# A change to a kernel

A Trainium2 kernel in raw Bass. Each change is traced through the code before it is run; then its result is given, and at the end why.

## The inputs

The reference program's inputs, by name, type and shape:

~~~text
x: float32 [12500, 32]
src: int32 [400000]
dst: int32 [400000]
edge_attr_10: float32 [400000, 10]
edge_attr_3: float32 [400000, 3]
edge_attr_32: float32 [400000, 32]
edge_weight: float32 [400000]
L1_gnn_u: float32 [1, 4]
L1_gnn_m1_g1: float32 [64]
L1_gnn_m1_b1: float32 [64]
L1_gnn_m1_w1: float32 [64, 64]
L1_gnn_m1_c1: float32 [64]
L1_gnn_m1_g2: float32 [64]
L1_gnn_m1_b2: float32 [64]
L1_gnn_m1_w2: float32 [64, 64]
L1_gnn_m1_c2: float32 [64]
L1_gnn_m1_g3: float32 [64]
L1_gnn_m1_b3: float32 [64]
L1_gnn_m1_w3: float32 [64, 64]
L1_gnn_m1_c3: float32 [64]
L1_gnn_m2_g1: float32 [96]
L1_gnn_m2_b1: float32 [96]
L1_gnn_m2_w1: float32 [96, 96]
L1_gnn_m2_c1: float32 [96]
L1_gnn_m2_g2: float32 [96]
L1_gnn_m2_b2: float32 [96]
L1_gnn_m2_w2: float32 [96, 96]
L1_gnn_m2_c2: float32 [96]
L1_gnn_m2_g3: float32 [96]
L1_gnn_m2_b3: float32 [96]
L1_gnn_m2_w3: float32 [96, 32]
L1_gnn_m2_c3: float32 [32]
L2_gnn_w: float32 [4, 32, 32]
L2_gnn_fc_w: float32 [1, 64]
L2_gnn_fc_b: float32 [1]
L2_gnn_bias: float32 [32]
L3_gnn_fc1_w1: float32 [10, 16]
L3_gnn_fc1_w2: float32 [16, 512]
L3_gnn_fc2_w1: float32 [10, 16]
L3_gnn_fc2_w2: float32 [16, 384]
~~~

## The kernel

This version passes the check below. Parts that the changes do not touch are left out, as marked.

~~~python
from contextlib import ExitStack
import numpy as np
import concourse.bass as bass
from concourse import mybir
P = 128
T = 5
SLOTS = 5
N, E, F = 12500, 400000, 32
NB = -(-N // P)
NP = NB * P
GROUPS = E // (P * T)
ITERS = GROUPS // SLOTS
COLS = E // P
# ... lines 14 to 21 left out
AX = mybir.AxisListType
# ... lines 23 to 41 left out
def rep(ap, axis, n):
    a = ap.unsqueeze(axis)
    shape = list(a.shape)
    shape[axis] = n
    return a.broadcast_to(shape)
def cut(ap, **sizes):
    return ap.rearrange("p (t w) -> p t w", **sizes)
# ... lines 49 to 65 left out
RAMP_BANK = 4
# ... lines 67 to 87 left out
    before = further + GROUPS - 1
# ... lines 89 to 91 left out
    before = further + g
# ... lines 93 to 106 left out
    before = further + g
# ... lines 108 to 110 left out
            mm = nc.tensor.matmul(m["ps"][7][:, 0:width], hot[:, t * P:(t + 1) * P], rows[:, t, :],
                                  start=t == 0, stop=t == T - 1)
# ... lines 113 to 171 left out
                link(nc.vector.tensor_copy(before, m["ps"][5][0:GC, c:c + 1]))
# ... lines 173 to 194 left out
                nc.tensor.transpose(m["ps"][c][0:GC, 0:P], m["least"][:, cols], m["ident"][:, :])
                mm = nc.tensor.transpose(m["ps"][c][0:GC, P:2 * P], m["most"][:, cols], m["ident"][:, :])
            mm.then_inc(s["turned"], 1)
            pe.wait_ge(s["counted"], ONE + 1)
            nc.tensor.matmul(m["ps"][5][0:GC, 0:SLOTS], m["before"][0:GC, 0:GC], m["wide"][0:GC, :], start=True, stop=True)
            nc.tensor.matmul(m["ps"][6][0:GC, 0:SLOTS], m["ones"][0:GC, 0:GC], m["wide"][0:GC, :],
                             start=True, stop=True).then_inc(s["prefixed"], 1)
# ... lines 202 to 217 left out
                mm = nc.tensor.transpose(m["ps"][k][0:width, (i % 4) * P:(i % 4 + 1) * P], m["keys"][:, i * P:i * P + width],
                                         m["ident"][:, :])
        mm.then_inc(s["turned"], 1)
def turn_keys_act(nc, act, m, s, cols):
    whole_tiles, banks = full_rows(cols)
# ... lines 223 to 233 left out
    whole_tiles, banks = full_rows(cols)
# ... lines 235 to 240 left out
def stage_keys(nc, m, s):
    with nc.Block() as block:
        @block.sync
        def _(sp):
# ... lines 245 to 250 left out
            turn_keys_sp(sp, m, s, COLS, m["dst_rows"])
            sp.wait_ge(s["stored"], 32)
        @block.vector
        def _(dve):
# ... lines 255 to 261 left out
            link(nc.vector.tensor_tensor(keys, keys, rep(m["firsts"][:, :], 2, T), ALU.subtract))
# ... lines 263 to 266 left out
        def _(pe):
            pe.wait_ge(s["keyed"], ONE + 1)
            turn_keys_pe(nc, m, s, COLS)
        @block.scalar
        def _(act):
            turn_keys_act(nc, act, m, s, COLS)
def stage_setup(nc, m, s):
    with nc.Block() as block:
        @block.sync
        def _(sp):
            sp.dma_start(m["src_int"][:, :], m["src"]).then_inc(s["loaded"], 16)
            sp.dma_start(m["x"][:, :], m["x_in"]).then_inc(s["x_loaded"], 16)
            sp.wait_ge(s["x_loaded"], 16)
            with sp.Fori(0, ITERS) as i:
                for j in range(SLOTS):
                    sp.wait_ge(s["attr_used"][j], ONE + i)
                    sp.dma_start(m["attr"][j][:, :], m["edge_attr"][:, bass.ds((SLOTS * i + j) * T * F, T * F)]
                                 ).then_inc(s["attr_in"][j], 16)
        @block.scalar
        def _(act):
            with act.Fori(0, ITERS) as i:
                for j in range(SLOTS):
                    act.wait_ge(s["attr_in"][j], 16 * (i + 1))
                    act.wait_ge(s["attr_used"][j], ONE + i)
                    nc.scalar.square(m["attr_square"][j][:, :], m["attr"][j][:, :]).then_inc(s["squared"], 1)
        @block.gpsimd
        def _(pool):
            nc.gpsimd.iota(m["ramp"][:, :], [[1, P]], base=0, channel_multiplier=0,
                           allow_small_or_imprecise_dtypes=True).then_inc(s["iota"], 1)
            nc.gpsimd.iota(m["starts"][:, :], [[P, NB]], base=0, channel_multiplier=0,
                           allow_small_or_imprecise_dtypes=True).then_inc(s["iota"], 1)
            nc.gpsimd.iota(m["part"][:, :], [[0, 1]], base=0, channel_multiplier=1,
                           allow_small_or_imprecise_dtypes=True).then_inc(s["iota"], 1)
        @block.vector
        def _(dve):
            link = Chain(dve, s["step"])
            nc.vector.memset(m["ones"][:, :], 1.0)
            nc.vector.memset(m["zero_row"][:, :], 0.0)
            nc.vector.memset(m["zeros"][:, :], 0.0).then_inc(s["zero"], 1)
            dve.wait_ge(s["iota"], ONE + 3)
            nc.vector.tensor_scalar(m["ident"][:, :], m["ramp"][:, :], m["part"][:, :], None, ALU.is_equal)
            nc.vector.tensor_scalar(m["before"][:, :], m["ramp"][:, :], m["part"][:, :], None, ALU.is_gt)
            dve.wait_ge(s["loaded"], 16)
            link(nc.vector.tensor_single_scalar(m["ints"][:, :], m["src_int"][:, :], P - 1, ALU.bitwise_and))
            link(nc.vector.tensor_copy(m["low"][:, :], m["ints"][:, :]))
            link(nc.vector.tensor_single_scalar(m["ints"][:, :], m["src_int"][:, :], 7, ALU.arith_shift_right))
            link(nc.vector.tensor_copy(m["high"][:, :], m["ints"][:, :]))
            link(nc.vector.tensor_copy(m["whole_src"][:, :], m["src_int"][:, :]))
            nc.vector.tensor_copy(m["ident_half"][:, :], m["ident"][:, :])
            with dve.Fori(0, ITERS) as i:
                for j in range(SLOTS):
                    dve.wait_ge(s["counted"][j], ONE + i)
                    cols = bass.ds((SLOTS * i + j) * T, T)
                    nc.vector.tensor_tensor(cut(m["hot_low"][j][:, :], t=T), rep(m["low"][:, cols], 2, P),
                                            rep(m["ramp"][:, :], 1, T), ALU.is_equal)
                    nc.vector.tensor_tensor(cut(m["hot_high"][j][:, :], t=T), rep(m["high"][:, cols], 2, NB),
                                            rep(m["ramp"][:, 0:NB], 1, T), ALU.is_equal).then_inc(s["hot"], 1)
            dve.wait_ge(s["histogram"], ONE + 1)
            nc.vector.tensor_copy(m["lane_counts"][:, :], m["ps"][3][:, 0:T * NB])
            nc.vector.tensor_reduce(m["out_deg"][:, :], m["ps"][3][:, 0:T * NB].rearrange("p (t b) -> p b t", t=T), AX.X, ALU.add)
            by_feature = lambda bank: bank[:, 0:T * F].rearrange("p (t f) -> p f t", f=F)
            nc.vector.tensor_reduce(m["attr_sum"][:, 0:F], by_feature(m["ps"][1]), AX.X, ALU.add)
            nc.vector.tensor_reduce(m["attr_sum"][:, F:2 * F], by_feature(m["ps"][2]), AX.X, ALU.add)
        @block.tensor
        def _(pe):
            pe.wait_ge(s["zero"], ONE + 1)
            for k in (1, 2):
                nc.tensor.matmul(m["ps"][k][:, 0:T * F], m["zeros"][:, :], m["zero_row"][:, 0:T * F], start=True, stop=False,
                                 skip_group_check=True)
            nc.tensor.matmul(m["ps"][3][:, 0:T * NB], m["zeros"][:, :], m["zero_row"][:, 0:T * NB], start=True, stop=False,
                             skip_group_check=True)
            with pe.Fori(0, ITERS) as i:
                for j in range(SLOTS):
                    pe.wait_ge(s["hot"], ONE + SLOTS * i + j + 1)
                    pe.sem_inc(s["going"], 1)
                    for t in range(T):
                        mm = nc.tensor.matmul(m["ps"][3][:, t * NB:(t + 1) * NB], m["hot_low"][j][:, t * P:(t + 1) * P],
                                              m["hot_high"][j][:, t * NB:(t + 1) * NB],
                                              start=False, stop=False, skip_group_check=True)
                    mm.then_inc(s["counted"][j], 1)
                    pe.wait_ge(s["squared"], ONE + SLOTS * i + j + 1)
                    nc.tensor.matmul(m["ps"][1][:, 0:T * F], m["ones"][:, :], m["attr"][j][:, :],
                                     start=False, stop=False, skip_group_check=True)
                    nc.tensor.matmul(m["ps"][2][:, 0:T * F], m["ones"][:, :], m["attr_square"][j][:, :],
                                     start=False, stop=False, skip_group_check=True).then_inc(s["attr_used"][j], 1)
            nc.tensor.matmul(m["ps"][3][:, 0:T * NB], m["zeros"][:, :], m["zero_row"][:, 0:T * NB], start=False, stop=True,
                             skip_group_check=True).then_inc(s["histogram"], 1)
COUNT_BANK = 6
RANKED = (3, 2)
RANKED_FROM = (0, RANKED[0] * ITERS)
assert sum(RANKED) == SLOTS
class Ranks:
    def __init__(self, nc, m, s, stage, look_bank, ramp):
        self.nc, self.m, self.s, self.per, self.first = nc, m, s, RANKED[stage], RANKED_FROM[stage]
        self.look, self.ramp = m["ps"][look_bank][:, 0:T * NB], ramp
# ... lines 362 to 371 left out
    def hot_dve(self, dve, i, n):
        nc, m, s = self.nc, self.m, self.s
        q, cols = self.at(i, n), self.cols(i, n)
        nc.vector.tensor_tensor(cut(m["hot_low"][n][:, :], t=T), rep(m["low"][:, cols], 2, P), rep(self.ramp(P), 1, T), ALU.is_equal)
        nc.vector.tensor_tensor(cut(m["hot_high"][n][:, :], t=T), rep(m["high"][:, cols], 2, NB), rep(self.ramp(NB), 1, T),
                                ALU.is_equal).then_inc(s["rank_split"], 1)
        dve.wait_ge(s["src_row_in"][n], 16 * (i + 1))
        for t in range(T):
            here = slice(t * P, (t + 1) * P)
            ins = nc.vector.scalar_tensor_tensor(m["equal"][n][:, here], m["src_row"][n][:, here],
                                                 m["whole_src"][:, bass.ds((self.first + q) * T + t, 1)], m["before"][:, :],
                                                 ALU.is_equal, ALU.mult)
        ins.then_inc(s["rank_hot"], 1)
    def turn_pe(self, pe, i, n):
# ... lines 386 to 390 left out
        for t in range(T):
            mm = nc.tensor.matmul(m["ps"][2 + t // 4][:, t % 4 * P:(t % 4 + 1) * P], m["hot_low"][n][:, t * P:(t + 1) * P],
# ... lines 393 to 402 left out
    def look_pe(self, pe, i, n):
# ... lines 404 to 409 left out
        for t in range(T):
            tile, wide = slice(t * P, (t + 1) * P), slice(t * NB, (t + 1) * NB)
            nc.tensor.matmul(self.look[:, wide], m["low_turned"][:, tile], m["counts"][:, wide], start=True, stop=False)
            nc.tensor.matmul(self.look[:, wide], m["equal"][n][:, tile], m["hot_high"][n][:, wide], start=False, stop=True)
        for t in range(T):
            tile, wide = slice(t * P, (t + 1) * P), slice(t * NB, (t + 1) * NB)
            mm = nc.tensor.matmul(m["ps"][COUNT_BANK][:, wide], m["hot_low"][n][:, tile], m["hot_high"][n][:, wide],
                                  start=False, stop=False, skip_group_check=True)
        mm.then_inc(s["rank_looked"], 1)
    def pick_dve(self, dve, i, n):
# ... lines 420 to 423 left out
        nc.vector.tensor_tensor(m["picked"][:, :], self.look, m["hot_high"][n][:, :], ALU.mult).then_inc(s["rank_picked"], 1)
    def place_dve(self, dve, i, n):
        nc, m, s = self.nc, self.m, self.s
        dve.wait_ge(s["rank_picked"], ONE + self.at(i, n) + 1)
        with nc.allow_low_precision(reason="one term of each sum is a whole number below 2 ** 24, the others are zero"):
            nc.vector.tensor_reduce(m["places"][:, self.cols(i, n)], cut(m["picked"][:, :], t=T), AX.X, ALU.add).then_inc(s["rank_placed"], 1)
RANK_SEMS = "rank_hot rank_split rank_low rank_turned rank_looked rank_picked rank_placed"
def stage_convolve(nc, m, s):
    W = F + 1
    x = m["x"][:, :].rearrange("p (b f) -> p b f", f=F)
    ranks = Ranks(nc, m, s, 0, 5, lambda n: m["ps"][RAMP_BANK][:, 0:n])
# ... lines 435 to 440 left out
            mm = nc.tensor.matmul(m["ps"][0][32 * q:32 * q + 2 * K16, 0:QE], m["w_hidden"][rows, :], m["emb"][j][rows, :], start=True, stop=True)
# ... lines 442 to 449 left out
    with nc.Block() as block:
# ... lines 451 to 472 left out
            link(nc.vector.tensor_copy(m["ps"][RAMP_BANK][:, 0:P], m["ramp"][:, :]))
# ... lines 474 to 515 left out
        def _(pe):
            pe.wait_ge(s["scaled_hidden"], ONE + 2)
            nc.tensor.matmul(m["ps"][COUNT_BANK][:, 0:T * NB], m["ident"][:, :], m["base"][:, :], start=True, stop=False,
                             skip_group_check=True)
# ... lines 520 to 530 left out
        def _(sp):
# ... lines 532 to 558 left out
            with sp.Fori(1, ITERS) as i:
                for j in range(SLOTS):
                    load(i, j)
                    store(i - 1, j)
                    if j < ranks.per:
                        ranks.load_sp(sp, i, j)
# ... lines 565 to 601 left out
def stage_bases(nc, m, s):
# ... lines 603 to 605 left out
    with nc.Block() as block:
# ... lines 607 to 618 left out
            link(nc.vector.tensor_copy(total, m["ps"][1][:, 0:NB]))
# ... lines 620 to 628 left out
            link(nc.vector.tensor_tensor(at, at, m["ps"][0][:, 0:NB], ALU.add))
# ... lines 630 to 634 left out
        def _(pe):
            pe.wait_ge(s["spanned"], ONE + 1)
            nc.tensor.matmul(m["ps"][0][:, 0:NB], m["before"][:, :], m["spans"][:, :], start=True, stop=True)
            nc.tensor.matmul(m["ps"][1][:, 0:NB], m["ones"][:, :], m["spans"][:, :], start=True, stop=True).then_inc(s["prefixed"], 1)
def stage_edges_first(nc, m, s):
    x = m["x"][:, :].rearrange("p (b f) -> p b f", f=F)
    tmp = m["tmp"][:, :].rearrange("p (b f) -> p b f", f=F)
    product = lambda: m["banks"][0:H, 4 * 512:4 * 512 + T * P]
    ranks = Ranks(nc, m, s, 1, 7, lambda n: m["ramp"][:, 0:n])
    with nc.Block() as block:
        @block.sync
        def _(sp):
            sp.dma_start(m["x_table"].rearrange("(b p) f -> p b f", p=P), x).then_inc(s["stored"], 16)
            for k, name in enumerate(("m1_w1", "m1_c1", "m1_g1", "m1_b1")):
                sp.dma_start(m["sb_" + name][:, :], m[name]).then_inc(s["weights"], 16)
            def load(i, j):
                g = SLOTS * i + j
                sp.wait_ge(s["turned"][j], ONE + i)
                sp.dma_start(m["index"][j][:, :], m["src"][:, bass.ds(g * T, T)]).then_inc(s["indexed"][j], 16)
                sp.dma_start(cut(m["rows"][j][:, :], t=T)[:, :, F:C2],
                             cut(m["edge_attr"][:, bass.ds(g * T * F, T * F)], t=T)).then_inc(s["attr_in"][j], 16)
            for j in range(SLOTS):
                load(0, j)
            for n in range(ranks.per):
                ranks.load_sp(sp, 0, n)
            with sp.Fori(1, ITERS) as i:
                for j in range(SLOTS):
                    load(i, j)
                    if j % 2 and j // 2 < ranks.per:
                        ranks.load_sp(sp, i, j // 2)
# ... lines 665 to 679 left out
        def _(dve):
            link = Chain(dve, s["step"])
            link(nc.vector.tensor_tensor(tmp, x, rep(m["out_deg"][:, :], 2, F), ALU.mult))
            link(nc.vector.tensor_reduce(m["sums"][:, 0:F], m["tmp"][:, :].rearrange("p (b f) -> p f b", f=F), AX.X, ALU.add))
            link(nc.vector.tensor_tensor(tmp, tmp, x, ALU.mult))
            nc.vector.tensor_reduce(m["sums"][:, F:C2], m["tmp"][:, :].rearrange("p (b f) -> p f b", f=F), AX.X,
                                    ALU.add).then_inc(s["node_sums"], 1)
            dve.wait_ge(s["totals"], ONE + 1)
            for k in range(2):
                row = m["total_row"][0:1, k * C2:(k + 1) * C2]
                nc.vector.tensor_copy(row[:, 0:F], m["ps"][0][0:1, k * F:(k + 1) * F])
                ins = nc.vector.tensor_copy(row[:, F:C2], m["attr_sum"][0:1, k * F:(k + 1) * F])
            ins.then_inc(s["rowed"], 1)
            dve.wait_ge(s["columns"], ONE + 1)
            link(nc.vector.tensor_copy(m["bn"][0:C2, 0:2], m["ps"][0][0:C2, 0:2]))
            dve.wait_ge(s["weights"], 64)
            norm_columns(nc, dve, link, s, 1, m["bn"], E, m["sb_m1_g1"][:, :], m["sb_m1_b1"][:, :], C2)
            nc.vector.tensor_scalar(m["w"][0:C2, 0:H], m["sb_m1_w1"][:, :], m["bn"][0:C2, 2:3], None, ALU.mult).then_inc(s["folded"], 1)
            dve.wait_ge(s["shifted"], ONE + 1)
            link(nc.vector.tensor_tensor(m["bias"][0:H, 0:1], m["sb_m1_c1"][:, :], m["ps"][0][0:H, 0:1], ALU.add))
            nc.vector.tensor_scalar(m["bias"][0:H, 1:2], m["bias"][0:H, 0:1], SLOPE, None, ALU.mult).then_inc(s["biased"], 1)
            def flip(i, j):
                k = j % 2
                dve.wait_ge(s["turned"][j], ONE + i + 1)
                dve.wait_ge(s["multiplied"], ONE + (SLOTS * i + max(j - 1, 0)))
                nc.vector.tensor_copy(m["flipped"][k][:, 0:512], m["ps"][0][0:C2, :])
                nc.vector.tensor_copy(m["flipped"][k][:, 512:], m["ps"][1][0:C2, 0:P]).then_inc(s["flipped"], 1)
            def bend(i, j):
                g = SLOTS * i + j
                if j >= SLOTS - ranks.per:
                    ranks.pick_dve(dve, i, j - (SLOTS - ranks.per))
# ... lines 711 to 715 left out
                if j >= SLOTS - ranks.per:
                    ranks.place_dve(dve, i, j - (SLOTS - ranks.per))
# ... lines 718 to 720 left out
                if j < ranks.per:
                    ranks.hot_dve(dve, i, j)
# ... lines 723 to 726 left out
        def _(act):
            roots_act(nc, act, s, 1, m["bn"][0:C2, 1:2])
            act.wait_ge(s["biased"], ONE + 1)
            with act.Fori(0, ITERS) as i:
                for j in range(SLOTS):
# ... lines 732 to 737 left out
                    if 1 <= j < 1 + ranks.per:
                        ranks.low_act(act, i, j - 1)
# ... lines 740 to 742 left out
        def _(pe):
            pe.wait_ge(s["node_sums"], ONE + 1)
            nc.tensor.matmul(m["ps"][0][:, 0:C2], m["ones"][:, :], m["sums"][:, :], start=True, stop=True).then_inc(s["totals"], 1)
            pe.wait_ge(s["rowed"], ONE + 1)
            for k in range(2):
                mm = nc.tensor.matmul(m["ps"][0][0:C2, k:k + 1], m["total_row"][0:1, k * C2:(k + 1) * C2], m["ones"][0:1, 0:1],
# ... lines 749 to 751 left out
            nc.tensor.matmul(m["ps"][0][0:H, 0:1], m["sb_m1_w1"][:, :], m["bn"][0:C2, 3:4], start=True, stop=True).then_inc(s["shifted"], 1)
# ... lines 753 to 762 left out
            def multiply(i, j):
# ... lines 764 to 768 left out
                nc.tensor.matmul(m["ps"][4][0:H, :], m["w"][0:C2, 0:H], flipped[:, 0:512], start=True, stop=True)
                nc.tensor.matmul(m["ps"][5][0:H, 0:P], m["w"][0:C2, 0:H], flipped[:, 512:],
                                 start=True, stop=True).then_inc(s["multiplied"], 1)
                if 1 <= j < 1 + ranks.per:
                    ranks.turn_pe(pe, i, j - 1)
                if 2 <= j < 2 + ranks.per:
                    ranks.look_pe(pe, i, j - 2)
# ... lines 776 to 800 left out
def stage_edges_second(nc, m, s):
    W = H + 1
    bank = lambda j: m["ps"][PRODUCT_BANKS[j]][:, 0:T * H]
# ... lines 804 to 838 left out
    def first_piece_act(act, i, j):
# ... lines 840 to 843 left out
        nc.scalar.copy(piece(j, 0), cut(m["rows"][j][:, :], t=T)).then_inc(s["piece"], 1)
    def square_act(act, i, j):
        g = SLOTS * i + j
        act.wait_ge(s["squares_used"], ONE + g)
        nc.scalar.square(m["ps"][5][:, 0:T * H], m["rows"][j][:, :]).then_inc(s["squared"], 1)
    def second_piece_act(act, i, j):
        act.wait_ge(s["rest"], ONE + SLOTS * i + j + 1)
        nc.scalar.copy(piece(j, 1), cut(m["rest"][:, :], t=T)).then_inc(s["second_piece"], 1)
# ... lines 852 to 860 left out
    def rest_pool(pool, i, j):
# ... lines 862 to 865 left out
        nc.gpsimd.tensor_tensor(cut(m["rest"][:, :], t=T), cut(m["rows"][j][:, :], t=T), piece(j, 0), ALU.subtract).then_inc(s["rest"], 1)
    def last_piece_pool(pool, i, j):
        g = SLOTS * i + j
        pool.wait_ge(s["second_piece"], ONE + g + 1)
        nc.gpsimd.tensor_tensor(piece(j, 2), cut(m["rest"][:, :], t=T), piece(j, 1), ALU.subtract).then_inc(s["split"], 1)
# ... lines 871 to 880 left out
    def squares_dve(dve, i, j):
        g = SLOTS * i + j
        dve.wait_ge(s["squared"], ONE + g + 1)
# ... lines 884 to 940 left out
            link(nc.vector.tensor_copy(m["ps"][RAMP_BANK][:, 0:P], m["ramp"][:, :]))
# ... lines 942 to 960 left out
            nc.tensor.matmul(m["ps"][0][:, 0:H], m["wide_shift"][0:H, :], m["sb_m1_w2"][:, :], start=True, stop=True).then_inc(s["shifted"], 1)
# ... lines 962 to 965 left out
                mm = nc.tensor.matmul(m["ps"][2][0:H, 0:1], m["square_acc"][:, t * H:(t + 1) * H], m["ones"][:, 0:1],
                                      start=t == 0, stop=t == T - 1)
# ... lines 968 to 974 left out
def stage_nodes(nc, m, s):
    W = H + 1
    SW = SLAB * P
    with nc.Block() as block:
# ... lines 979 to 1082 left out
                nc.vector.tensor_tensor(here, here, m["ps"][1][:, 0:SLAB * F], ALU.add).then_inc(s["added"], 1)
# ... lines 1084 to 1087 left out
        def _(pe):
            pe.wait_ge(s["summed"], ONE + 1)
            nc.tensor.matmul(m["ps"][0][0:H, 0:1], m["sums"][:, 0:H], m["ones"][:, 0:1], start=True, stop=True).then_inc(s["totals"], 1)
            pe.wait_ge(s["folded"], ONE + 1)
            nc.tensor.matmul(m["ps"][0][0:W, 0:H], m["fold3"][:, :], m["sb_m1_w3"][:, :], start=True, stop=True).then_inc(s["w3_made"], 1)
# ... lines 1093 to 1099 left out
                    nc.tensor.transpose(m["ps"][b // 4][0:W, cols], m["acc_slab"][:, b * W:(b + 1) * W], m["ident"][:, :])
                    mm = nc.tensor.transpose(m["ps"][2 + b // 4][0:F, cols], m["x_slab"][:, b * F:(b + 1) * F], m["ident"][:, :])
# ... lines 1102 to 1105 left out
                nc.tensor.matmul(m["ps"][4][0:H, :], m["w3"][0:W, :], m["acc_turned"][0:W, 0:512], start=True, stop=True)
                nc.tensor.matmul(m["ps"][5][0:H, 0:SW - 512], m["w3"][0:W, :], m["acc_turned"][0:W, 512:],
                                 start=True, stop=True).then_inc(s["agged"], 1)
# ... lines 1109 to 1112 left out
                    nc.tensor.matmul(m["ps"][6][0:wide, 0:1], m["sb_m2_w1a"][:, :], m["bn_agg"][0:H, 3:4], start=True, stop=False)
                    mm = nc.tensor.matmul(m["ps"][6][0:wide, 0:1], m["sb_m2_w1x"][:, :], m["bn_x"][0:F, 3:4], start=False, stop=True)
                else:
                    w = (m["sb_m2_w2"], m["sb_m2_w3"])[layer - 1]
                    mm = nc.tensor.matmul(m["ps"][6][0:wide, 0:1], w[:, :], m["bn_h"][0:W96, 3:4], start=True, stop=True)
# ... lines 1118 to 1134 left out
                    mm = nc.tensor.transpose(m["ps"][1][:, b * F:(b + 1) * F], m["out_slab"][:, b * P:(b + 1) * P], m["ident"][0:F, 0:F])
# ... lines 1136 to 1162 left out
                mm = nc.tensor.matmul(m["ps"][0][0:F, 2 * h:2 * h + 2], m["sb_w_out"][:, h * F:(h + 1) * F], m["sb_fc"][:, :],
                                      start=True, stop=True)
# ... lines 1165 to 1171 left out
                    mm = nc.tensor.transpose(m["ps"][2 + b // 4][0:F, b % 4 * P:(b % 4 + 1) * P],
                                             m["x_slab"][:, b * F:(b + 1) * F], m["ident"][:, :])
# ... lines 1174 to 1178 left out
                    mm = nc.tensor.matmul(m["ps"][1][:, b * 8:(b + 1) * 8], m["x_turned_slab"][:, b * P:(b + 1) * P], m["vectors"][:, :],
                                          start=True, stop=True)
                mm.then_inc(s["logits"], 1)
            pe.wait_ge(s["last_made"], ONE + 1)
            nc.tensor.matmul(m["ps"][0][0:1, 0:SCAN], m["scanned"][:, LONG - 1:LONG], m["ident"][0:SCAN, 0:SCAN],
                             start=True, stop=True).then_inc(s["last_turned"], 1)
            pe.wait_ge(s["carried"], ONE + 1)
            nc.tensor.matmul(m["ps"][0][0:SCAN, 128:129], m["carry_row"][0:1, 0:SCAN], m["ones"][0:1, 0:1],
                             start=True, stop=True).then_inc(s["carry_turned"], 1)
            pe.wait_ge(s["keyed"], ONE + 1)
            for c in range(STRIPS):
                mm = nc.tensor.transpose(m["ps"][4][:, c * SCAN:(c + 1) * SCAN], m["scanned"][:, c * P:(c + 1) * P], m["ident"][0:SCAN, 0:SCAN])
# ... lines 1191 to 1231 left out
            link(nc.vector.tensor_copy(row[:, 1:SCAN], m["ps"][0][0:1, 0:SCAN - 1]))
# ... lines 1233 to 1260 left out
def stage_attention_scatter(nc, m, s):
# ... lines 1262 to 1285 left out
    def own_pe(pe, i, j):
# ... lines 1287 to 1292 left out
        for t in range(T):
            mm = nc.tensor.matmul(owned(j, t), m["hot_turned"][j % 3][:, t * P:(t + 1) * P], of_window(first), start=t % 3 == 0, stop=True,
                                  skip_group_check=True)
        mm.then_inc(s["owned"], 1)
        with pe.If(n > 1), pe.Fori(1, n) as k:
# ... lines 1298 to 1300 left out
            for t in range(T):
                mm = nc.tensor.matmul(owned(j, t), m["turned_more"][:, t * P:(t + 1) * P], of_window(w), start=False, stop=True,
                                      skip_group_check=True)
# ... lines 1304 to 1358 left out
def stage_attention_weigh(nc, m, s):
# ... lines 1360 to 1391 left out
    def sums_dve(dve, i, j):
# ... lines 1393 to 1395 left out
        nc.vector.tensor_reduce(of_heads(now("totals", n)), logits(j).rearrange("p v e h -> p v h e"), AX.X, ALU.add).then_inc(s["totalled"], 1)
# ... lines 1397 to 1399 left out
        nc.vector.tensor_reduce(m["vec"][j][:, :].rearrange("p (v w) -> p v w", v=VG),
                                m["weighed"][j][:, :].rearrange("p (v w e) -> p v w e", v=VG, w=HF), AX.X, ALU.add).then_inc(s["summed"], 1)
# ... lines 1402 to 1696 left out
def stage_directions(nc, m, s):
    with nc.Block() as block:
        @block.sync
        def _(sp):
# ... lines 1701 to 1723 left out
            sp.dma_start(m["squared"][0:HALF_P, NB * F:HALF_WINDOWS * F], m["tmp"][HALF_P:P, :]).then_inc(s["halves_in"], 16)
            sp.dma_start(m["squared"][HALF_P:P, NB * F:(HALF_WINDOWS - 1) * F], m["tmp"][0:HALF_P, F:NB * F]).then_inc(s["halves_in"], 16)
# ... lines 1726 to 1730 left out
        def _(dve):
# ... lines 1732 to 1734 left out
            nc.vector.memset(m["squared"][HALF_P:P, (HALF_WINDOWS - 1) * F:HALF_WINDOWS * F], 0.0).then_inc(s["cleared"], 1)
# ... lines 1736 to 1780 left out
def stage_tensor_product(nc, m, s):
# ... lines 1782 to 1802 left out
    def hot(g, k):
# ... lines 1804 to 1855 left out
    def pool_pieces(pool, i, j):
# ... lines 1857 to 1859 left out
        nc.gpsimd.tensor_tensor(rest, cut(m["rows"][j][:, :], t=T)[:, :, U8:ST], piece(j, 0), ALU.subtract).then_inc(s["rest"], 1)
        pool.wait_ge(s["second_piece"], ONE + g + 1)
        nc.gpsimd.tensor_tensor(piece(j, 2), rest, piece(j, 1), ALU.subtract).then_inc(s["split"], 1)
    def pool_prepare(pool, i, j):
# ... lines 1864 to 1869 left out
        nc.gpsimd.tensor_tensor(part, u[:, :, 0:3, K16:2 * K16], rep(r, 3, K16), ALU.mult).then_inc(s["multiplied"], 1)
        nc.gpsimd.tensor_tensor(u[:, :, 0:3, 0:K16], rep(u[:, :, 3, K16:2 * K16], 2, 3), rep(r, 3, K16), ALU.mult).then_inc(s["multiplied"], 1)
# ... lines 1872 to 1882 left out
    def act_first_piece(act, i, j):
        act.wait_ge(s["edge_rows"], ONE + SLOTS * i + j + 1)
        nc.scalar.copy(piece(j, 0), cut(m["rows"][j][:, :], t=T)[:, :, U8:ST]).then_inc(s["piece"], 1)
    def act_second_piece(act, i, j):
        act.wait_ge(s["rest"], ONE + SLOTS * i + j + 1)
        nc.scalar.copy(piece(j, 1), cut(m["rest"][:, :], t=T)).then_inc(s["second_piece"], 1)
# ... lines 1889 to 1921 left out
    def dve_join(dve, i, j):
# ... lines 1923 to 1925 left out
        nc.vector.tensor_reduce(m["u"][:, :].rearrange("p (b w) -> p b w", w=F)[:, :, K16 + U8:F],
                                m["ps"][0][:, 0:T * OWN].rearrange("p (b k w) -> p b w k", k=PIECES, w=U8), AX.X, ALU.add).then_inc(s["joined"], 1)
    def dve_front(dve, i, j):
        g = SLOTS * i + j
        dve.wait_ge(s["multiplied"], ONE + 2 * (g + 1))
        nc.vector.tensor_reduce(blocks()[:, :, 3, 0:K16], m["dots"][:, :].rearrange("p (t c w) -> p t w c", t=T, c=3), AX.X, ALU.add).then_inc(s["prepared"], 1)
    def dve_first(dve, i, j, half):
# ... lines 1933 to 1935 left out
        for pair in range(2):
            dve.wait_ge(s["brackets"], ONE + CHUNKS * (SLOTS * i + j) + 2 * half + pair + 1)
            nc.vector.tensor_tensor(m["first"][2 * half + pair][:, :].rearrange("p (k e) -> p k e", k=2), bank_pair(4 + 2 * pair, width),
                                    rep(m["h1"][j][:, columns(half)], 1, 2), ALU.mult).then_inc(s["weighted"], 1)
# ... lines 1940 to 1946 left out
    def dve_totals(dve, i, j):
# ... lines 1948 to 1954 left out
        nc.vector.tensor_tensor(along, out[:, :, 1:4, 0:K16], rep(r, 3, K16), ALU.mult).then_inc(s["along"], 1)
        nc.vector.tensor_tensor(vectors, rep(out[:, :, 0, K16:K16 + U8], 2, 3), rep(r, 3, U8), ALU.mult).then_inc(s["vector_parts"], 1)
        dve.wait_ge(s["along"], ONE + g + 1)
        nc.vector.tensor_reduce(summed, along.rearrange("p t c w -> p t w c"), AX.X, ALU.add).then_inc(s["totalled"], 1)
# ... lines 1959 to 1961 left out
        nc.vector.tensor_tensor(cut(m["unbounded"][:, :], t=T), summed, out[:, :, 0, 0:K16], ALU.add).then_inc(s["summed_up"], 1)
# ... lines 1963 to 1968 left out
    def dve_rows(dve, i, j):
# ... lines 1970 to 1973 left out
        nc.vector.tensor_tensor(rows[:, :, K16:ST].rearrange("p t (w c) -> p t c w", c=3),
                                m["vectors"][:, :].rearrange("p (t c w) -> p t c w", t=T, c=3),
                                rep(rows[:, :, 0:U8], 2, 3), ALU.mult).then_inc(s["edge_rows"], 1)
# ... lines 1977 to 1993 left out
    def dve_first_visit(dve, i, j, n):
# ... lines 1995 to 1999 left out
        with dve.If(n > 1):
            hot(g, 1).then_inc(s["more_hot"], 1)
# ... lines 2002 to 2005 left out
    def dve_further_visits(dve, i, j, n):
        g = SLOTS * i + j
        with dve.If(n > 1):
            begin, visits, further = half_window_of(nc, dve, m, s, g)
            block_of_visit = lambda k: nc.s_assert_within(begin + k, 0, HALF_WINDOWS - 1, skip_runtime_bounds_check_because="visits end in the last window")
            with dve.If(visits > 2), dve.Fori(2, visits) as k:
# ... lines 2012 to 2015 left out
                hot(g, k).then_inc(s["more_hot"], 1)
# ... lines 2017 to 2134 left out
    def pe_own(pe, i, j, first):
# ... lines 2136 to 2141 left out
        for t in range(T):
            mm = nc.tensor.matmul(owned(t), m["hot_turned"][j % 3][:, t * P:(t + 1) * P], of_block(first), start=t == 0, stop=True,
                                  skip_group_check=True)
        mm.then_inc(s["owned"], 1)
    def pe_own_further(pe, i, j, n):
        g = SLOTS * i + j
        of_block = lambda b: m["x_pieces"][:, bass.ds(b * OWN, OWN)]
        with pe.If(n > 1):
            begin, visits, further = half_window_of(nc, pe, m, s, g)
            with pe.Fori(1, visits) as k:
# ... lines 2152 to 2154 left out
                for t in range(T):
                    mm = nc.tensor.matmul(owned(t), m["turned_more"][:, t * P:(t + 1) * P], of_block(b), start=False, stop=True,
                                          skip_group_check=True)
# ... lines 2158 to 2281 left out
def build(nc, d):
    with ExitStack() as ctx:
# ... lines 2284 to 2290 left out
        m["dirs_dram"] = nc.dram_tensor("dirs_dram", (P, COLS * 3), F32, kind="Internal").ap()
        m["second_dram"] = nc.dram_tensor("second_dram", (K16, U8, 8 * U8), F32, kind="Internal").ap()
        m["dst_rows"] = nc.dram_tensor("dst_rows", (COLS, P), F32, kind="Internal").ap()
        m["keys_dram"] = nc.dram_tensor("keys_dram", (P, COLS), F32, kind="Internal").ap()
# ... lines 2295 to 2297 left out
        def sb(name, cols, dt=F32, parts=P, into=None):
            t = (into or ctx).enter_context(nc.sbuf_tensor(f"{name}_{nc.next_id()}", [parts, cols], dt))
            m[name] = t
            return t
        def hot_tiles(scope, dt, n=SLOTS):
            sb("keys", COLS, into=scope); sb("onehot_more", T * P, dt, into=scope)
            m["onehot"] = [scope.enter_context(nc.sbuf_tensor(f"onehot_{nc.next_id()}", [P, T * P], dt)) for k in range(n)]
# ... lines 2305 to 2326 left out
        m["banks"] = ctx.enter_context(nc.psum_tensor("banks", [P, 8 * 512], F32))
# ... lines 2328 to 2330 left out
        sb("part", 1); sb("scrap", 64, I32, parts=1); sb("ramp", P); sb("starts", NB); sb("ident", P); sb("before", P); sb("ones", P); sb("attr_sum", 2 * F)
        sb("window", GROUPS, I32, parts=33)
        sb("a1_stats", 8); sb("square_sum", 1); sb("w", P)
        attention = ctx.enter_context(ExitStack())
        sb("places", COLS, I32, into=attention); sb("row_base", NB, I32, into=attention)
        whole = ctx.enter_context(ExitStack())
        sb("acc", HALF_WINDOWS * (H + 1), into=whole)
        spare = HALF_WINDOWS * (F + 1)
        m["low"] = m["acc"][:, spare:spare + COLS]; m["whole_src"] = m["acc"][:, spare + COLS:spare + 2 * COLS]
        assert spare + 2 * COLS <= HALF_WINDOWS * (H + 1)
        with ExitStack() as scope:
# ... lines 2342 to 2344 left out
            ranking = scope.enter_context(ExitStack())
            sb("high", COLS, BF16, into=ranking); sb("ident_half", P, BF16, into=ranking)
            sb("low_turned", T * P, into=ranking); sb("counts", T * NB, into=ranking); sb("picked", T * NB, into=ranking)
            m["base"], m["lane_counts"] = m["counts"], m["picked"]
            with ExitStack() as inner:
                sb("zeros", P, BF16, into=inner); sb("zero_row", 512, BF16, into=inner)
                sb("ints", COLS, I32, into=inner); sb("src_int", COLS, I32, into=inner)
                m["hot_low"] = [inner.enter_context(nc.sbuf_tensor(f"hot_low{j}", [P, T * P], BF16)) for j in range(SLOTS)]
                m["hot_high"] = [inner.enter_context(nc.sbuf_tensor(f"hot_high{j}", [P, T * NB], BF16)) for j in range(SLOTS)]
                m["attr"] = [inner.enter_context(nc.sbuf_tensor(f"attr{j}", [P, T * F], F32)) for j in range(SLOTS)]
                m["attr_square"] = [inner.enter_context(nc.sbuf_tensor(f"attr_square{j}", [P, T * F], F32)) for j in range(SLOTS)]
                stage_setup(nc, m, sems("setup", "going squared step zero loaded x_loaded iota hot histogram", "counted attr_in attr_used"))
            with ExitStack() as inner:
                sb("spans", NB, into=inner); sb("span_quotient", NB, I32, into=inner); sb("span_total", NB, into=inner)
                m["base_sum"] = [inner.enter_context(nc.sbuf_tensor(f"base_sum{k}", [P, NB], F32)) for k in range(2)]
                stage_bases(nc, m, sems("bases", "step spanned prefixed"))
            def rank_tiles(into, n):
                for name, cols, dt in (("hot_low", T * P, BF16), ("hot_high", T * NB, BF16), ("equal", T * P, BF16), ("src_row", T * P, I32)):
                    m[name] = [into.enter_context(nc.sbuf_tensor(f"{name}_{nc.next_id()}", [P, cols], dt)) for k in range(n)]
            with ExitStack() as turns:
                hot_tiles(turns, BF16)
                with ExitStack() as inner:
                    sb("ints", COLS, I32, into=inner); sb("floats", COLS, into=inner); sb("keys_int", COLS, I32, into=inner)
# ... lines 2368 to 2370 left out
                with ExitStack() as inner:
                    sb("firsts_int", GROUPS, I32, into=inner); sb("firsts", GROUPS, into=inner); sb("odd", GROUPS, into=inner)
                    sb("turn_words", GROUPS, I32, parts=1, into=inner); sb("row_first", GROUPS, I32, parts=1, into=inner); sb("row_visits", GROUPS, I32, parts=1, into=inner)
                    sb("rows_turned", full_rows(COLS)[1] * 4 * P, into=inner)
                    stage_keys(nc, m, sems("keys", "loaded step keyed worded stored turned copied key_out"))
                with ExitStack() as inner:
                    m["rows"] = [inner.enter_context(nc.sbuf_tensor(f"rows{j}", [P, T * SPLIT], BF16)) for j in range(SLOTS)]
                    m["index"] = [inner.enter_context(nc.sbuf_tensor(f"index{j}", [P, T], I32)) for j in range(SLOTS)]
                    m["emb"] = [inner.enter_context(nc.sbuf_tensor(f"emb{j}", [P, QE], F32)) for j in range(SLOTS)]
                    m["layer"] = [inner.enter_context(nc.sbuf_tensor(f"layer{j}", [P, QE], F32)) for j in range(SLOTS)]
                    sb("acc_moved", NB * (F + 1), into=inner)
                    m["key_row"] = [m["acc_moved"][:, j * T * P:(j + 1) * T * P] for j in range(SLOTS)]
                    m["hot_turned"] = [inner.enter_context(nc.sbuf_tensor(f"hot_turned{j}", [P, T * P], BF16)) for j in range(SLOTS)]
# ... lines 2384 to 2387 left out
            with ExitStack() as inner:
                def slots(name, cols, dt=F32, parts=P):
                    m[name] = [inner.enter_context(nc.sbuf_tensor(f"{name}_{nc.next_id()}", [parts, cols], dt))
                               for _ in range(SLOTS)]
                slots("rows", T * C2); slots("index", T, I32); slots("a1", T * P, parts=H)
                m["lift"] = [inner.enter_context(nc.sbuf_tensor(f"lift{j}", [H, T * P], F32)) for j in range(2)]
                m["flipped"] = [inner.enter_context(nc.sbuf_tensor(f"flipped{k}", [C2, T * P], F32)) for k in range(2)]
# ... lines 2395 to 2399 left out
            with ExitStack() as inner:
# ... lines 2401 to 2404 left out
                stage_edges_second(nc, m, sems(
                    "second", "step to_root rooted weights folded shifted biased lifted a2_made piece rest second_piece split used squared squares_used square_totals unit_rows "
# ... lines 2407 to 2503 left out
def laid_out(x, src, dst, edge_attr_10, edge_attr_3, edge_attr_32, edge_weight, **w):
# ... lines 2505 to 2511 left out
    out = dict(
# ... lines 2513 to 2515 left out
        edge_attr=by_group(edge_attr_32), edge_vec=by_group(edge_attr_3), edge_weight=by_group(edge_weight),
# ... lines 2517 to 2559 left out
~~~

## The check

Each version is built for the chip and then run in the instruction-level simulator with its race detector on. The run must end, and the outputs must be finite and agree with the reference within bounds. A version can fail by a data race, a semaphore race, a deadlock, NaN or inf, wrong values, a read of memory that it has not written, or a refusal by the build. The simulator fills memory that was never written with NaN and refuses most reads of bytes that still belong to an earlier tile.

## Change 1, to the kernel above

~~~diff
--- before.py
+++ after.py
@@ -640,7 +640,7 @@
     x = m["x"][:, :].rearrange("p (b f) -> p b f", f=F)
     tmp = m["tmp"][:, :].rearrange("p (b f) -> p b f", f=F)
     product = lambda: m["banks"][0:H, 4 * 512:4 * 512 + T * P]
-    ranks = Ranks(nc, m, s, 1, 7, lambda n: m["ramp"][:, 0:n])
+    ranks = Ranks(nc, m, s, 1, 7, lambda n: m["ps"][3][:, P:P + n])
     with nc.Block() as block:
         @block.sync
         def _(sp):
@@ -695,6 +695,7 @@
             dve.wait_ge(s["weights"], 64)
             norm_columns(nc, dve, link, s, 1, m["bn"], E, m["sb_m1_g1"][:, :], m["sb_m1_b1"][:, :], C2)
             nc.vector.tensor_scalar(m["w"][0:C2, 0:H], m["sb_m1_w1"][:, :], m["bn"][0:C2, 2:3], None, ALU.mult).then_inc(s["folded"], 1)
+            link(nc.vector.tensor_copy(m["ps"][3][:, P:2 * P], m["ramp"][:, :]))
             dve.wait_ge(s["shifted"], ONE + 1)
             link(nc.vector.tensor_tensor(m["bias"][0:H, 0:1], m["sb_m1_c1"][:, :], m["ps"][0][0:H, 0:1], ALU.add))
             nc.vector.tensor_scalar(m["bias"][0:H, 1:2], m["bias"][0:H, 0:1], SLOPE, None, ALU.mult).then_inc(s["biased"], 1)
~~~

### Trace

1. The diff, in order.
 - Hunk 1: the second `Ranks` object (stage 1, look bank 7) gets its ramp from `m["ps"][3][:, P:P + n]` instead of SBUF `m["ramp"][:, 0:n]`. With n = P that is bank 3 columns 128 to 255. With n = NB = 98 it is columns 128 to 225.
 - Hunk 2: one VectorE copy of `m["ramp"]` into bank 3 columns 128 to 255, linked on `step`, after the `folded` increment and before the wait on `shifted`.

2. Is the copy legal and in bounds? `ramp` is declared with the default F32 and 128 columns, and `banks` is F32, so VectorE writes 4-byte elements to PSUM. Columns 128 to 255 lie inside the 512 of one bank. SBUF use does not grow.

3. Who writes the bytes before the first read? The `iota` of `stage_setup` fills `ramp`, and the copy fills the bank. The link goes through `Chain`, whose body is left out; the next linked instruction and the loop follow on the same queue. `hot_dve` runs inside the later loop, so the ramp is written first.

4. Are the new reads legal? `hot_dve` compares `rep(m["low"][:, cols], 2, P)` with `rep(self.ramp(P), 1, T)`. `low` is a slice of `acc` in SBUF, `high` is SBUF, and only the ramp is in PSUM. That is one PSUM tensor input per instruction, within the PSUM page's limit.

5. Do the neighbours of the copy disturb it? PE uses bank 0 for `totals`, the columns and `shifted` here. The printed PE lines before the loop name only `ps[0]`. The copy is in bank 3, so it meets none of them.

6. Who else uses bank 3 in the loop? `turn_pe` writes `m["ps"][2 + t // 4][:, t % 4 * P:(t % 4 + 1) * P]`. For t = 0 to 3 that is bank 2. For t = 4 it is bank 3 columns 0 to 127. The ramp columns 128 to 255 are not overwritten, and a start flag clears bits only, so the values stay right. The bank is shared all the same, on all four quadrants.

7. The other banks in this stage: 0 and 1 are read by `flip`, 4 and 5 take the product, 6 the counts, 7 the look. None of them is the new one.

8. Can `turn_pe` write bank 3 while `hot_dve` reads it? In trip i, `hot_dve(i, 0)` and `hot_dve(i, 1)` run for j = 0 and 1. PE runs `turn_pe(i, 0)` in `multiply(i, 1)` and `turn_pe(i, 1)` in `multiply(i, 2)`. The first turn reads `hot_low[0]`, so it must follow `hot_dve(i, 0)`. `hot_low[1]` is another buffer, so that data does not hold the turn back for `hot_dve(i, 1)`.

9. Does the VectorE queue order `hot_dve(i, 1)` ahead of that turn? The call stands at the indentation of `bend`'s body, after pick and place. The product that `bend` would use is signalled by `.then_inc(s["multiplied"], 1)`, issued before `ranks.turn_pe(pe, i, j - 1)`. For i = 0, `multiply(0, 1)` raises `multiplied` to ONE + 2, then PE enters `turn_pe(0, 0)`. VectorE can meanwhile reach `hot_dve(0, 1)`. Inside it the two compares come before its only printed wait, on `src_row_in`, which is a DMA semaphore. The loop driver (723 to 726) and the waits in `bend` and `turn_pe` are left out, so an unseen wait cannot be excluded. No printed wait makes one side follow the other.

10. Does the same happen at other trips? `hot_dve(i + 1, 0)` comes after the picks of trip i at j = 3 and 4, which consume `look_pe`, which consumes the turned tiles. That pair looks ordered. The pair `turn_pe(i, 0)` with `hot_dve(i, 1)` recurs for i = 0, 62 and 124 (ITERS = 125).

11. ScalarE also runs `low_act(i, 0)` at j = 1, whose body is left out; by its name and `low_turned` it evacuates the turned banks. A read of bank 3 there beside VectorE's read would be a second conflict. The Trainium skill's PSUM page says two engines on one bank and quadrant at once collide, at disjoint columns and for two reads too. Before the change the compares read SBUF, so nothing of VectorE was in bank 3 during the loop.

12. Weighing. Values, initialisation, legality and space close. No semaphore count changes outside `step`, so a deadlock has no source. The standing fault is the unordered VectorE read of bank 3 in `hot_dve(i, 1)` against the PE write of tile t = 4 in `turn_pe(i, 0)`, first met in trip 0. The forecast is a data race by PSUM bank conflict, with the remaining doubt on the left-out waits.

Verdict before the run: it fails with a data race (chance of passing: 15 in 100).

### Result

The version failed with a data race.

~~~text
PsumBankConflict: PSUM bank conflict (core 0): DVE READ(banks) and the earlier PE WRITE(banks) both use PSUM bank 3, partitions 0-31, and nothing orders them: the earlier instruction is PE instruction #17572 and engine DVE is only synchronized with PE instructions through #17567.
Prior Instruction I-4025 :  PE Matmult out=[dt.float32@banks_set+1536:[[4096, 128], [1, 128]]] in=[dt.bfloat16@ident_half_79_set:[[128, 128], [1, 128]], dt.bfloat16@hot_low_3113_set+512:[[640, 128], [1, 128]]] start_tensor_calc=True stop_tensor_calc=True tile_size=(128, 128) tile_position=(0, 0)  update:S[first_rank_turned]++1
Current Instruction I-3483 : DVE TensorTensor out=[dt.bfloat16@hot_low_3114_set:[[640, 128], [1, 640]]] in=[dt.float32@acc_69_set+8348:[[12740, 128], [1, 5], [0, 128]], dt.float32@banks_set+1664:[[4096, 128], [0, 5], [1, 128]]] op=AluOpType.is_equal 
~~~

## Trying a fix

Steps 8 and 9 found it: `banks_set+1664` is the ramp read by `hot_dve(0, 1)`. `banks_set+1536` is tile t = 4 of `turn_pe(0, 0)`, PE #17572; DVE knows PE only through #17567. A repair must keep every turn of a trip behind both compares of that trip.

~~~diff
--- before.py
+++ after.py
@@ -772,4 +772,5 @@
                                  start=True, stop=True).then_inc(s["multiplied"], 1)
                 if 1 <= j < 1 + ranks.per:
+                    pe.wait_ge(s["rank_split"], ONE + ranks.per * (i + 1))
                     ranks.turn_pe(pe, i, j - 1)
                 if 2 <= j < 2 + ranks.per:
~~~

Both calls of `hot_dve` in a trip raise `rank_split` once, so the wait puts both ramp reads before the first turn, and likely before ScalarE's bank read. The next trip's reads likely follow through the picks. The new risk is a deadlock, but the message shows DVE reaching `hot_dve(0, 1)` without the turn, and the increment precedes its DMA wait. Left-out waits and counts keep some doubt. Chance of passing: 85 in 100.

The patched version passed the check.

The run bears out the wait on `rank_split` and showed no deadlock; the patched version was not run on a chip. The patch cures the fault and keeps the ramp in bank 3. The sentence that a repair must keep every turn of a trip behind both compares is too strict: the reported pair is `turn_pe(i, 0)` with `hot_dve(i, 1)`, and either order of the two would keep them apart, though a read of bank 3 by ScalarE would need its own order. It gives up the overlap of `turn_pe(i, 0)` with the compares of `hot_dve(i, 1)`. At j = 2 the same wait is already satisfied and adds nothing. The forecast guessed at left-out lines for ScalarE's read and the next trip's order.

## Why change 1 failed

The Trainium skill's PSUM page decides the case: two engines are kept apart by bank and quadrant, not by address. Before the change the compares read SBUF `m["ramp"]`, so those of `hot_dve(i, 1)` needed no order against `turn_pe(i, 0)`, which reads the other `hot_low` slot.

By that page a chip would be harmed when the two accesses overlap in time: `PSUM_COLLISION`, status 1004, and mostly wrong data for the reader.

The trace in hindsight. The forecast was right, and by the real cause. Steps 6, 8 and 9 decided it: the shared bank, the separate `hot_low` slots, and no printed wait between the turn and the next slot's compares.

Step 9 rested partly on left-out lines (the waits of `turn_pe`, the loop driver), and the message settles that doubt. Step 10's "looks ordered" agrees with the patched version's pass, which adds no wait on VectorE. The waits in the picks stay unseen. Step 11's ScalarE read rests on the unseen `low_act`. If that read follows the turn, as is likely, the added wait orders it behind the compares too.

To carry over. When a constant moves from SBUF into a spare part of a PSUM bank, list every engine that uses any column of that bank in the same 32-partition quadrants while the constant is read or written there. For each access by another engine, find what orders it against the constant's reads and writes. Disjoint columns do not help, and a neighbouring slot's buffer does not carry the order.
